# A change to a kernel

A Trainium2 kernel in Tile. Each change is traced through the code before it is run; then its result is given, and at the end why.

## The inputs

From the reference program:

~~~python
kernel_name = 'mk_sandwich_d1_jaxref_r4_ddaa05'
_drawn_inputs = setup_inputs
def setup_inputs(seed: int=0):
    np.random.seed(seed)
    _w = jnp.asarray
    def _L0_attn_setup():
        import jax, jax.numpy as jnp
        import numpy as np
        import math
        D_MODEL = 512
        N_HEADS = 16
        D_HEAD = 128
        BATCH = 2
        SEQ = 512
        key = jax.random.key(seed)
        ks = jax.random.split(key, 5)
        std = 0.02
        x = jax.random.normal(ks[0], (BATCH, SEQ, D_MODEL), dtype=jnp.float32)
        W_Q = std * jax.random.normal(ks[1], (N_HEADS, D_HEAD, D_MODEL), dtype=jnp.float32)
        W_K = std * jax.random.normal(ks[2], (N_HEADS, D_HEAD, D_MODEL), dtype=jnp.float32)
        W_V = std * jax.random.normal(ks[3], (N_HEADS, D_HEAD, D_MODEL), dtype=jnp.float32)
        W_O = std * jax.random.normal(ks[4], (N_HEADS, D_MODEL, D_HEAD), dtype=jnp.float32)
        return {'x': x, 'W_Q': W_Q, 'W_K': W_K, 'W_V': W_V, 'W_O': W_O}
    _L0_attn_in = _L0_attn_setup()
    def _L0_ffn_setup():
        import jax, jax.numpy as jnp
        import numpy as np
        D_MODEL = 512
        HIDDEN = int(2 * D_MODEL * 4 / 3)
        def ternary_quant(w):
            s = jnp.mean(jnp.abs(w))
            q = jnp.clip(jnp.round(w / s), -1.0, 1.0) * s
            return w + jax.lax.stop_gradient(q - w)
        key = jax.random.key(seed)
        k0, k1, k2, k3 = jax.random.split(key, 4)
        x = jax.random.normal(k0, (4, 1024, D_MODEL), dtype=jnp.float32)
        std_in = 1.0 / np.sqrt(D_MODEL)
        std_h = 1.0 / np.sqrt(HIDDEN)
        w1 = jax.random.uniform(k1, (HIDDEN, D_MODEL), jnp.float32, -std_in, std_in)
        w3 = jax.random.uniform(k2, (HIDDEN, D_MODEL), jnp.float32, -std_in, std_in)
        w2 = jax.random.uniform(k3, (D_MODEL, HIDDEN), jnp.float32, -std_h, std_h)
        return {'x': x, 'w1': w1, 'w3': w3, 'w2': w2}
    _L0_ffn_in = _L0_ffn_setup()
    _d = {'L0_attn_x': _L0_attn_in['x'], 'L0_attn_W_Q': _L0_attn_in['W_Q'], 'L0_attn_W_K': _L0_attn_in['W_K'], 'L0_attn_W_V': _L0_attn_in['W_V'], 'L0_attn_W_O': _L0_attn_in['W_O'], 'L0_ffn_w1': _L0_ffn_in['w1'], 'L0_ffn_w3': _L0_ffn_in['w3'], 'L0_ffn_w2': _L0_ffn_in['w2']}
    _x0 = _d['L0_attn_x']
    _d['L0_attn_x'] = jax.random.normal(jax.random.fold_in(jax.random.key(seed), 1), (2, 1024, 512), dtype=_x0.dtype)
    del _x0
    return _d
def setup_inputs(seed=0):
    import zlib
    import numpy as np
    out = dict(_drawn_inputs(seed))
    spreads = {}
    factors = {}
    for name, (base, spread) in spreads.items():
        noise = np.random.default_rng([zlib.crc32(name.encode()), seed]).standard_normal(out[name].shape)
        drawn = base * np.exp(spread * noise) if base else spread * noise
        out[name] = jnp.asarray(drawn.astype(out[name].dtype))
    for name, factor in factors.items():
        out[name] = (out[name] * factor).astype(out[name].dtype)
    return out
~~~

## The kernel

This version passes the check below.

~~~python
from contextlib import ExitStack
import concourse.bass as bass
import concourse.tile as tile
from concourse import mybir
from concourse.bass import ds, ts
from concourse.masks import make_identity
from concourse._compat import with_exitstack
FP = mybir.dt.float32
FR = mybir.dt.float32r
U16 = mybir.dt.uint16
AF = mybir.ActivationFunctionType
ALU = mybir.AluOpType
AX = mybir.AxisListType
PSUM = bass.MemoryType.PSUM
P = 128
EPS = 1e-5
MASKED = -1.0e9
KEPT = 3.0e38
@with_exitstack
def sandwich_kernel(
    ctx: ExitStack,
    tc: tile.TileContext,
    x: bass.AP,
    wq: bass.AP,
    wk: bass.AP,
    wv: bass.AP,
    wo: bass.AP,
    w1: bass.AP,
    w3: bass.AP,
    w2: bass.AP,
    out: bass.AP,
):
    nc = tc.nc
    B, S, D = x.shape
    NP = wq.shape[0]
    F = w1.shape[1]
    NC = D // P
    NT = S // P
    QB = 512
    QT = QB // P
    TB = 512
    NF = (F + P - 1) // P
    FL = F - (NF - 1) * P
    FC = 455
    NS = F // FC
    assert NS * FC == F and B == 2 and S == 2 * TB and NC == 4
    SCALE = 1.0 / float(P) ** 0.5
    const = ctx.enter_context(tc.tile_pool(name="const", bufs=1))
    ident = const.tile([P, P], FP, name="ident")
    make_identity(nc, ident)
    causal = const.tile([P, P], FP, name="causal")
    nc.gpsimd.memset(causal, KEPT)
    nc.gpsimd.affine_select(
        out=causal, in_=causal, compare_op=ALU.is_ge, fill=MASKED,
        base=0, pattern=[[-1, P]], channel_multiplier=1,
    )
    ones = const.tile([P, P], FP, name="ones")
    nc.gpsimd.memset(ones, 1.0)
    eps = const.tile([P, 1], FP, name="eps")
    nc.gpsimd.memset(eps, EPS)
    keep = ctx.enter_context(tc.tile_pool(name="keep", bufs=1))
    acc = keep.tile([P, NT, D], FP, name="acc")
    scales = [keep.tile([P, 3], FP, name=f"scales{k}") for k in range(3)]
    mv_in = [keep.tile([P, NT, 2], FP, name=f"mv_in{b}") for b in range(B)]
    mv_mid = [keep.tile([P, NT, 2], FP, name=f"mv_mid{b}") for b in range(B)]
    r_mid = [keep.tile([P, NT], FP, name=f"r_mid{b}") for b in range(B)]
    small = ctx.enter_context(tc.tile_pool(name="small", bufs=4))
    xblocks = ctx.enter_context(tc.tile_pool(name="xblocks", bufs=8))
    dram = ctx.enter_context(
        tc.tile_pool(name="dram", bufs=1, space=bass.MemoryType.DRAM)
    )
    mid0 = dram.tile([S, D], FP, name="mid0")
    def row_stats(mv, src):
        st = small.tile([P, nc.vector.BN_STATS_DIM], FP, name="bnst")
        nc.vector.bn_stats(out=st, in_=src)
        nc.vector.bn_aggr(out=mv, in_=st)
    def reciprocal_std(mv, n, r=None):
        if r is None:
            r = small.tile([P, n], FP, name="rstd", tag=f"rstd{n}")
        nc.scalar.activation(r, mv[:, :, 1], AF.Sqrt, bias=eps)
        nc.vector.reciprocal(r, r)
        return r
    def normalise(dst, src, mv, r, t):
        nc.vector.tensor_scalar(
            dst, src, mv[:, t, 0:1], r[:, t : t + 1], ALU.subtract, ALU.mult
        )
    def pieces(k):
        if k < 2:
            w = (w1, w3)[k]
            return [
                (w[ts(c, P), ts(j, FC)], P, FC) for c in range(NC) for j in range(NS)
            ]
        return [
            (w2[ds(c * P, P if c < NF - 1 else FL), :], P if c < NF - 1 else FL, D)
            for c in range(NF)
        ]
    def mean_abs_units(k, pool, psum_pool):
        todo = pieces(k)
        part = keep.tile([P, len(todo)], FP, name=f"part{k}")
        def one(n):
            src, rows, cols = todo[n]
            if n == 0:
                nc.gpsimd.memset(part, 0.0)
            raw = pool.tile([P, D], FP, name="xt")
            nc.sync.dma_start(raw[:rows, :cols], src)
            nc.vector.tensor_reduce(
                part[:rows, n : n + 1], raw[:rows, :cols], axis=AX.X, op=ALU.add,
                apply_absolute_value=True,
            )
        def last():
            tot = small.tile([P, 1], FP, name="wtot")
            nc.vector.tensor_reduce(tot, part, axis=AX.X, op=ALU.add)
            ps = psum_pool.tile([P, 512], FP, name="tr")
            nc.tensor.matmul(ps[:, 0:1], lhsT=ones, rhs=tot, start=True, stop=True)
            for i, f in enumerate((0.5, -0.5, 1.0)):
                nc.vector.tensor_scalar(
                    scales[k][:, i : i + 1], ps[:, 0:1], 1.0 / (D * F), f,
                    ALU.mult, ALU.mult,
                )
        return [lambda n=n: one(n) for n in range(len(todo))] + [last]
    def ternary(dst, w, sc, tmp):
        nc.gpsimd.tensor_scalar(tmp, w, sc[:, 1:2], None, ALU.is_lt)
        nc.vector.scalar_tensor_tensor(dst, w, sc[:, 0:1], tmp, ALU.is_gt, ALU.subtract)
    split = {}
    def split_unit(b, tb, t, stage, psum_pool, tag):
        if t == 0:
            split[b, tb] = [xblocks.tile([P, 2, TB], FR, name="xb") for _ in range(4)]
        bl = split[b, tb]
        tt = tb * QT + t
        xt = stage.tile([P, D], FP, name="xt")
        if b == 0:
            nc.sync.dma_start(xt, mid0[ts(tt, P), :])
            src = xt
        else:
            src = acc[:, tt, :]
        normalise(xt, src, mv_mid[b], r_mid[b], tt)
        ps = psum_pool.tile([P, NC, P], FP, name="trx", tag=tag)
        for c in range(NC):
            nc.tensor.transpose(ps[:, c, :], xt[:, ts(c, P)], ident)
        for h in range(2):
            hi, lo = bl[h][:, :, ts(t, P)], bl[2 + h][:, :, ts(t, P)]
            nc.scalar.copy(hi, ps[:, 2 * h : 2 * h + 2, :])
            nc.vector.tensor_tensor(lo, ps[:, 2 * h : 2 * h + 2, :], hi, ALU.subtract)
    with ExitStack() as att:
        ppool = att.enter_context(tc.tile_pool(name="p", bufs=2))
        wpool = att.enter_context(tc.tile_pool(name="w", bufs=6))
        cpool = att.enter_context(tc.tile_pool(name="c", bufs=2))
        qkpool = att.enter_context(tc.tile_pool(name="qk", bufs=2))
        vpool = att.enter_context(tc.tile_pool(name="v", bufs=2))
        hpool = att.enter_context(tc.tile_pool(name="half", bufs=2))
        htpool = att.enter_context(tc.tile_pool(name="halfT", bufs=4))
        ptpool = att.enter_context(tc.tile_pool(name="pt", bufs=2))
        zpool = att.enter_context(tc.tile_pool(name="z", bufs=2))
        tpool = att.enter_context(tc.tile_pool(name="t", bufs=3))
        xpool = att.enter_context(tc.tile_pool(name="x", bufs=3))
        ps_s = att.enter_context(tc.tile_pool(name="ps_s", bufs=2, space=PSUM))
        ps_t = att.enter_context(tc.tile_pool(name="ps_t", bufs=1, space=PSUM))
        ps_m = att.enter_context(tc.tile_pool(name="ps_m", bufs=3, space=PSUM))
        xs, blocks, r_in = {}, {}, {}
        def stats_unit(b, t):
            if b == 0:
                xt = acc[:, t, :]
            else:
                xt = xpool.tile([P, D], FP, name="xt")
            nc.sync.dma_start(xt, x[b, ts(t, P), :])
            row_stats(mv_in[b][:, t, :], xt)
        def std_unit(b, t0, n):
            if b not in r_in:
                r_in[b] = keep.tile([P, NT], FP, name=f"r_in{b}")
            reciprocal_std(mv_in[b][:, t0 : t0 + n, :], n, r_in[b][:, t0 : t0 + n])
        def block_unit(b, t):
            k, tl = divmod(t, QT)
            if tl == 0:
                blocks[b, k] = [xblocks.tile([P, 2, TB], FP, name="xb") for _ in range(2)]
            if b == 0:
                src = xt = acc[:, t, :]
            else:
                src = xt = xpool.tile([P, D], FP, name="xt")
                nc.sync.dma_start(xt, x[b, ts(t, P), :])
            normalise(xt, src, mv_in[b], r_in[b], t)
            ps = ps_t.tile([P, NC, P], FP, name="tr")
            for c in range(NC):
                nc.tensor.transpose(ps[:, c, :], xt[:, ts(c, P)], ident)
            for j in range(2):
                dst = blocks[b, k][j][:, :, ts(tl, P)]
                if b == 0 and j == 1:
                    nc.vector.tensor_copy(dst, ps[:, 2 * j : 2 * j + 2, :])
                else:
                    nc.scalar.copy(dst, ps[:, 2 * j : 2 * j + 2, :])
        def sums_unit(b):
            eng = nc.vector if b == 0 else nc.gpsimd
            (b11, b21), (b12, b22) = blocks[b, 0], blocks[b, 1]
            t1, t2, t3, t4 = (xblocks.tile([P, 2, TB], FP, name="xb") for _ in range(4))
            eng.tensor_tensor(t1, b12, b11, ALU.subtract)
            eng.tensor_tensor(t2, b22, t1, ALU.subtract)
            eng.tensor_tensor(t3, b22, b12, ALU.subtract)
            eng.tensor_tensor(t4, b21, t2, ALU.subtract)
            xs[b] = [b11, b21, b22, t4, t1, t2, t3]
        weights = {}
        def load_weight(kind, pr):
            w = wpool.tile([P, NC, 2 * P], FP, name="w_sb")
            if kind == 3:
                nc.sync.dma_start(w, wo[pr].rearrange("p h (c d) -> p (h c) d", c=2))
                weights[kind, pr] = w.rearrange("p (h c) d -> p h (c d)", h=2)
                return
            nc.sync.dma_start(w, (wq, wk, wv)[kind][pr])
            a11, a12 = w[:, 0:2, 0:P], w[:, 2:4, 0:P]
            a21, a22 = w[:, 0:2, P : 2 * P], w[:, 2:4, P : 2 * P]
            sums = cpool.tile([P, 4, 2, P], FP, name="sums")
            s1, s2, s3, s4 = (sums[:, k] for k in range(4))
            nc.gpsimd.tensor_tensor(s1, a21, a22, ALU.add)
            nc.gpsimd.tensor_tensor(s2, s1, a11, ALU.subtract)
            nc.gpsimd.tensor_tensor(s3, a11, a21, ALU.subtract)
            nc.gpsimd.tensor_tensor(s4, a12, s2, ALU.subtract)
            weights[kind, pr] = [a11, a12, s4, a22, s1, s2, s3]
        proj = {}
        def project_units(g, kind):
            b, pr = divmod(g, NP)
            held = {}
            def product(n, ps, start):
                a, bb = weights[kind, pr][n - 1], xs[b][n - 1]
                for c in range(2):
                    if kind < 2:
                        nc.tensor.matmul(
                            ps, lhsT=a[:, c, :], rhs=bb[:, c, :],
                            start=start and c == 0, stop=True, skip_group_check=True,
                        )
                        continue
                    for t in range(QT):
                        nc.tensor.matmul(
                            ps[:, ts(t, P)], lhsT=bb[:, c, ts(t, P)], rhs=a[:, c, :],
                            start=start and c == 0 and t == 0, stop=True,
                            skip_group_check=True,
                        )
            scale = SCALE if kind == 0 else 1.0
            def part(i, k):
                if kind < 2:
                    return proj[g, kind][:, i, ts(k, TB)]
                return proj[g, kind][:, ts(k, QT), ts(i, P)]
            def shaped(ps):
                return ps if kind < 2 else ps.rearrange("p (t e) -> p t e", t=QT)
            def copy(dst, ps):
                if kind == 0:
                    nc.scalar.mul(dst, ps, SCALE)
                else:
                    nc.scalar.copy(dst, ps)
            def keep_copy(name, ps):
                held[name] = tpool.tile([P, TB], FP, name="held")
                copy(held[name], ps)
            def plus(dst, ps, name):
                other = shaped(held[name])
                if kind == 0:
                    nc.vector.scalar_tensor_tensor(
                        dst, shaped(ps), SCALE, other, ALU.mult, ALU.add
                    )
                else:
                    nc.vector.tensor_tensor(dst, shaped(ps), other, ALU.add)
            def u1():
                if kind < 2:
                    proj[g, kind] = qkpool.tile([P, 2, S], FP, name=("q", "k")[kind])
                else:
                    proj[g, kind] = vpool.tile([P, NT, 2 * P], FP, name="v_sb")
                held["x"] = ps_m.tile([P, TB], FP, name="mm")
                product(1, held["x"], True)
                keep_copy("p1", held["x"])
            def u2():
                held["y"] = ps_m.tile([P, TB], FP, name="mm")
                product(2, held["y"], True)
                plus(part(0, 0), held["y"], "p1")
            def u3():
                product(6, held["x"], False)
                keep_copy("u2", held["x"])
            def u4():
                product(5, held["y"], True)
                keep_copy("p5", held["y"])
            def u5():
                product(7, held["x"], False)
                plus(part(1, 1), held["x"], "p5")
            def u6():
                product(3, held["y"], False)
                plus(part(0, 1), held["y"], "u2")
            def u7():
                product(4, held["x"], False)
                copy(part(1, 0), shaped(held["x"]))
            return [u1, u2, u3, u4, u5, u6, u7]
        zs = {}
        def output_units(g):
            b, pr = divmod(g, NP)
            def unit(t):
                ps = ps_m.tile([P, TB], FP, name="mm")
                for j in range(2):
                    nc.tensor.matmul(
                        ps, lhsT=zs[g][:, j, ts(t, P)], rhs=weights[3, pr][:, j, :],
                        start=(j == 0), stop=(j == 1),
                    )
                if pr == 0:
                    nc.vector.tensor_copy(acc[:, t, :], ps)
                else:
                    nc.vector.tensor_tensor(acc[:, t, :], ps, acc[:, t, :], ALU.add)
            return [lambda t=t: unit(t) for t in range(NT)]
        def scores(n, i):
            g, j = divmod(n, 2)
            qT, kT = proj[g, 0][:, j, :], proj[g, 1][:, j, :]
            L = (i + 1) * P
            s_ps = ps_s.tile([P, S], FP, name="s_ps")
            for k0 in range(0, L, 512):
                kl = min(512, L - k0)
                nc.tensor.matmul(
                    s_ps[:, ds(k0, kl)], lhsT=qT[:, ts(i, P)], rhs=kT[:, ds(k0, kl)],
                    start=True, stop=True,
                )
            nc.vector.tensor_tensor(
                s_ps[:, ts(i, P)], s_ps[:, ts(i, P)], causal, ALU.min
            )
            nm = small.tile([P, 1], FP, name="nm")
            nc.vector.tensor_reduce(
                nm, s_ps[:, :L], axis=AX.X, op=ALU.max, negate=True
            )
            p_sb = ppool.tile([P, S], FP, name="p_sb")
            rs = small.tile([P, 1], FP, name="rs")
            nc.scalar.activation(
                p_sb[:, :L], s_ps[:, :L], AF.Exp, bias=nm, accum_out=rs
            )
            ri = small.tile([P, 1], FP, name="ri")
            nc.vector.reciprocal(ri, rs)
            nc.vector.tensor_scalar(p_sb[:, :L], p_sb[:, :L], ri, None, ALU.mult)
            words = p_sb.bitcast(U16).rearrange("p (k two) -> p k two", two=2)
            turned = []
            for k, engine in ((0, "scalar"), (1, "gpsimd")):
                half = hpool.tile([P, S], U16, name="half", tag=f"half{k}")
                if engine == "scalar":
                    nc.scalar.copy(half[:, :L], words[:, :L, k])
                else:
                    nc.gpsimd.tensor_copy(half[:, :L], words[:, :L, k])
                halfT = htpool.tile([P, NT, P], U16, name="halfT", tag=f"halfT{k}")
                nc.sync.dma_start_transpose(halfT[:, 0 : i + 1, :], half[:, :L])
                turned.append(halfT)
            return turned
        pts = {}
        def join(i, turned):
            qb, il = divmod(i, QT)
            if il == 0:
                pts[qb] = [
                    ptpool.tile([P, QT, QB], FP, name="pt") for _ in range(qb + 1)
                ]
            for g in range(qb + 1):
                m = min(QT, i + 1 - g * QT)
                words = pts[qb][g].bitcast(U16).rearrange(
                    "p t (q two) -> p t q two", two=2
                )
                for k in range(2):
                    nc.vector.tensor_copy(
                        words[:, 0:m, ts(il, P), k],
                        turned[k][:, g * QT : g * QT + m, :],
                    )
        def values(n, qb):
            g, j = divmod(n, 2)
            if j == 0 and qb == 0:
                zs[g] = zpool.tile([P, 2, S], FP, name="zT")
            ps = ps_m.tile([P, TB], FP, name="mm")
            last = (qb + 1) * QT - 1
            for kt in range(last + 1):
                c0 = max(0, kt - qb * QT) * P
                nc.tensor.matmul(
                    ps[:, c0:QB],
                    lhsT=proj[g, 2][:, kt, ts(j, P)],
                    rhs=pts[qb][kt // QT][:, kt % QT, c0:QB],
                    start=(kt == 0),
                    stop=(kt == last),
                )
            nc.scalar.copy(zs[g][:, j, ts(qb, QB)], ps)
        def middle_units(b):
            mv = small.tile([P, NT, 2], FP, name="mv", tag="mv8")
            held = {}
            def first(t):
                row_stats(mv[:, t, :], acc[:, t, :])
                if t == NT - 1:
                    held["r"] = reciprocal_std(mv, NT)
            def second(t):
                xt = xpool.tile([P, D], FP, name="xt")
                nc.sync.dma_start(xt, x[b, ts(t, P), :])
                normalise(acc[:, t, :], acc[:, t, :], mv, held["r"], t)
                nc.vector.tensor_tensor(acc[:, t, :], acc[:, t, :], xt, ALU.add)
                row_stats(mv_mid[b][:, t, :], acc[:, t, :])
                if b == 0:
                    nc.sync.dma_start(mid0[ts(t, P), :], acc[:, t, :])
                if t == NT - 1:
                    reciprocal_std(mv_mid[b], NT, r_mid[b])
            return [lambda t=t: first(t) for t in range(NT)] + [
                lambda t=t: second(t) for t in range(NT)
            ]
        G = B * NP
        N = 2 * G
        for t in range(NT):
            stats_unit(0, t)
            if t % QT == QT - 1:
                std_unit(0, t + 1 - QT, QT)
        for kind in range(3):
            load_weight(kind, 0)
        for t in range(NT):
            block_unit(0, t)
        sums_unit(0)
        for kind in range(3):
            for u in project_units(0, kind):
                u()
        side = []
        for k in range(3):
            side += mean_abs_units(k, xpool, ps_t)
        side += [lambda t=t: stats_unit(1, t) for t in range(NT)]
        side += [lambda: std_unit(1, 0, NT)]
        order = [(n, i) for n in range(N) for i in range(NT)]
        live = {}
        def look(idx):
            if idx < len(order):
                live[order[idx]] = scores(*order[idx])
        AHEAD = 3
        for idx in range(AHEAD):
            look(idx)
        for n in range(N):
            g, j = divmod(n, 2)
            b, pr = divmod(g, NP)
            fill = [[], []]
            if j == 0:
                load_weight(3, pr)
                if g > 0:
                    fill[0] += output_units(g - 1)
                if g == NP - 1:
                    fill[0] += [lambda t=t: block_unit(1, t) for t in range(NT)]
                    fill[0] += [lambda: sums_unit(1)]
                if g + 1 < G:
                    load_weight(0, (g + 1) % NP)
                    fill[1] += project_units(g + 1, 0)
                if g == NP:
                    fill[1] += middle_units(0)
            else:
                if g + 1 < G:
                    load_weight(1, (g + 1) % NP)
                    fill[0] += project_units(g + 1, 1)
                    load_weight(2, (g + 1) % NP)
                    fill[1] += project_units(g + 1, 2)
                else:
                    fill[0] += [
                        lambda t=t: split_unit(0, 0, t, xpool, ps_t, "tr")
                        for t in range(QT)
                    ]
            for i in range(NT):
                todo = fill[i // QT]
                k = i % QT
                per = (len(todo) + QT - 1) // QT
                join(i, live.pop((n, i)))
                for u in todo[k * per : (k + 1) * per]:
                    u()
                look(n * NT + i + AHEAD)
                if i % QT == QT - 1:
                    values(n, i // QT)
                if i % 2 == 1 and side:
                    side.pop(0)()
        for u in output_units(G - 1):
            u()
        for u in middle_units(1):
            u()
    with ExitStack() as ffn:
        tpool = ffn.enter_context(tc.tile_pool(name="tern", bufs=1))
        rpool = ffn.enter_context(tc.tile_pool(name="r", bufs=4))
        gpool = ffn.enter_context(tc.tile_pool(name="g", bufs=3))
        spool = ffn.enter_context(tc.tile_pool(name="s", bufs=2))
        ypool = ffn.enter_context(tc.tile_pool(name="y", bufs=2))
        xpool = ffn.enter_context(tc.tile_pool(name="xf", bufs=4))
        ps_h = ffn.enter_context(tc.tile_pool(name="ps_h", bufs=2, space=PSUM))
        ps_y = ffn.enter_context(tc.tile_pool(name="ps_y", bufs=1, space=PSUM))
        t1 = [tpool.tile([P, NC, P], FR, name=f"t1_{f}") for f in range(NF)]
        t3 = [tpool.tile([P, NC, P], FR, name=f"t3_{f}") for f in range(NF)]
        t2 = [tpool.tile([P, D], FR, name=f"t2_{f}") for f in range(NF)]
        def ternary_in(f):
            fl = P if f < NF - 1 else FL
            for k, (w, t) in enumerate(((w1, t1), (w3, t3))):
                raw = rpool.tile([P, NC, P], FP, name="raw")
                nc.sync.dma_start(
                    raw[:, :, :fl],
                    w[:, ds(f * P, fl)].rearrange("(c p) f -> p c f", p=P),
                )
                tmp = rpool.tile([P, NC, P], FP, name="tmp")
                ternary(t[f][:, :, :fl], raw[:, :, :fl], scales[k], tmp[:, :, :fl])
        def ternary_out(f):
            fl = P if f < NF - 1 else FL
            raw = rpool.tile([P, D], FP, name="raw")
            nc.sync.dma_start(raw[:fl, :], w2[ds(f * P, fl), :])
            tmp = rpool.tile([P, D], FP, name="tmp")
            ternary(t2[f][:fl, :], raw[:fl, :], scales[2][:fl], tmp[:fl, :])
        gs, yps = {}, {}
        def hidden(b, tb, f):
            fl = P if f < NF - 1 else FL
            h1 = ps_h.tile([P, TB], FP, name="h1")
            h3 = ps_h.tile([P, TB], FP, name="h3")
            bl = split[b, tb]
            for ps, t in ((h1, t1[f]), (h3, t3[f])):
                for c in range(NC):
                    for k in range(2):
                        nc.tensor.matmul(
                            ps[:fl, :],
                            lhsT=t[:, c, :fl],
                            rhs=bl[2 * k + c // 2][:, c % 2, :],
                            start=(c == 0 and k == 0),
                            stop=(c == NC - 1 and k == 1),
                        )
            sl = spool.tile([P, TB], FP, name="sl")
            nc.scalar.activation(
                sl[:fl, :], h1[:fl, :], AF.Silu, scale=scales[0][:fl, 2:3]
            )
            g = spool.tile([P, TB], FP, name="g")
            nc.vector.scalar_tensor_tensor(
                g[:fl, :], h3[:fl, :], scales[1][:fl, 2:3], sl[:fl, :],
                ALU.mult, ALU.mult,
            )
            gh = gpool.tile([P, TB], FR, name="gh")
            nc.scalar.copy(gh[:fl, :], g[:fl, :])
            gl = gpool.tile([P, TB], FR, name="gl")
            nc.vector.tensor_tensor(gl[:fl, :], g[:fl, :], gh[:fl, :], ALU.subtract)
            gs[b, tb, f] = (gh, gl)
        def down(b, tb, f):
            fl = P if f < NF - 1 else FL
            if f == 0:
                yps[b, tb] = [ps_y.tile([P, D], FP, name=f"yp{t}") for t in range(QT)]
            for t in range(QT):
                for k, part in enumerate(gs[b, tb, f]):
                    nc.tensor.matmul(
                        yps[b, tb][t],
                        lhsT=part[:fl, ts(t, P)],
                        rhs=t2[f][:fl, :],
                        start=(f == 0 and k == 0),
                        stop=(f == NF - 1 and k == 1),
                    )
        def finish(b, tb):
            y = ypool.tile([P, QT, D], FP, name="y")
            mv = small.tile([P, QT, 2], FP, name="mvy", tag="mv4")
            for t in range(QT):
                nc.scalar.activation(
                    y[:, t, :], yps[b, tb][t], AF.Copy, scale=scales[2][:, 2:3]
                )
                row_stats(mv[:, t, :], y[:, t, :])
            r = reciprocal_std(mv, QT)
            for t in range(QT):
                tt = tb * QT + t
                normalise(y[:, t, :], y[:, t, :], mv, r, t)
                res = acc[:, tt, :]
                if b == 0:
                    res = xpool.tile([P, D], FP, name="res")
                    nc.sync.dma_start(res, mid0[ts(tt, P), :])
                nc.gpsimd.tensor_tensor(y[:, t, :], y[:, t, :], res, ALU.add)
                nc.sync.dma_start(out[b, ts(tt, P), :], y[:, t, :])
        steps = [(b, tb, f) for b in range(B) for tb in range(S // TB) for f in range(NF)]
        ternary_in(0)
        hidden(*steps[0])
        for n, (b, tb, f) in enumerate(steps):
            if n < NF:
                ternary_out(f)
                if f + 1 < NF:
                    ternary_in(f + 1)
            after = n // NF + 1
            if f in (2, 4, 6, 8) and after < len(steps) // NF:
                nb, ntb, _ = steps[after * NF]
                split_unit(nb, ntb, (f - 2) // 2, xpool, ps_h, "h1")
            if n + 1 < len(steps):
                hidden(*steps[n + 1])
            down(b, tb, f)
            if f == NF - 1:
                finish(b, tb)
def kernel(**inputs):
    import numpy as np
    import concourse.bacc as bacc
    from concourse.bass_utils import run_bass_kernel_spmd
    a = {k.replace("L0_", ""): np.asarray(v) for k, v in inputs.items()}
    x = a["attn_x"]
    H, E, D = a["attn_W_Q"].shape
    C = D // P
    def by_pair(w):
        w = w.reshape(H // 2, 2, E, C, P).transpose(0, 4, 3, 1, 2)
        return w.reshape(H // 2, P, C, 2 * E)
    arrays = {
        "x": x,
        "wq": by_pair(a["attn_W_Q"]),
        "wk": by_pair(a["attn_W_K"]),
        "wv": by_pair(a["attn_W_V"]),
        "wo": a["attn_W_O"].reshape(H // 2, 2, D, E).transpose(0, 3, 1, 2),
        "w1": a["ffn_w1"].T,
        "w3": a["ffn_w3"].T,
        "w2": a["ffn_w2"].T,
    }
    arrays = {k: np.ascontiguousarray(v) for k, v in arrays.items()}
    nc = bacc.Bacc("TRN2", target_bir_lowering=False, num_devices=1)
    args = [
        nc.dram_tensor(k, v.shape, mybir.dt.from_np(v.dtype), kind="ExternalInput").ap()
        for k, v in arrays.items()
    ]
    o = nc.dram_tensor("out", x.shape, FP, kind="ExternalOutput").ap()
    with tile.TileContext(nc) as tc:
        sandwich_kernel(tc, *args, o)
    r = run_bass_kernel_spmd(nc, [arrays], core_ids=[0])
    return r.results[0]["out"]
~~~

## The check

Each version is built for the chip and then run in the instruction-level simulator with its race detector on. The run must end, and the outputs must be finite and agree with the reference within bounds. A version can fail by a data race, a semaphore race, a deadlock, NaN or inf, wrong values, a read of memory that it has not written, or a refusal by the build. The simulator fills memory that was never written with NaN and refuses most reads of bytes that still belong to an earlier tile. Tile gives a tile its slot at its first write; tiles of one tag take their slots in the order in which the code first writes them, while other ready work may be reordered; a deadlock over slots is found when the kernel is built. The race detector takes semaphore waits and drains, with what follows from them, as order. Queue order serves between TensorE's matmuls and transposes, except in the row-tile case below; on another engine it does not order a compute instruction's write after an earlier compute instruction's read, whatever the distance. It also counts as data races, when nothing orders them, two engines on one PSUM bank and 32-partition quadrant, reads included; two matmuls from different row tiles of one tiling mode into one bank and quadrant; and two Pool instructions in which different Q7 cores both read or both write the same 16 partitions, the cores being counted from each operand's start partition. A wait on an engine's compute instruction covers its earlier compute instructions. Most reads of SBUF or PSUM bytes last written under another tensor's name are refused, padding included.

## Change 1, to the kernel above

~~~diff
--- before.py
+++ after.py
@@ -110,7 +110,7 @@
         def last():
             tot = small.tile([P, 1], FP, name="wtot")
             nc.vector.tensor_reduce(tot, part, axis=AX.X, op=ALU.add)
-            ps = psum_pool.tile([P, 512], FP, name="tr")
+            ps = psum_pool.tile([P, 512], FP, name="tr", tag="mm")
             nc.tensor.matmul(ps[:, 0:1], lhsT=ones, rhs=tot, start=True, stop=True)
             for i, f in enumerate((0.5, -0.5, 1.0)):
                 nc.vector.tensor_scalar(
@@ -149,13 +149,12 @@
         vpool = att.enter_context(tc.tile_pool(name="v", bufs=2))
         hpool = att.enter_context(tc.tile_pool(name="half", bufs=2))
         htpool = att.enter_context(tc.tile_pool(name="halfT", bufs=4))
-        ptpool = att.enter_context(tc.tile_pool(name="pt", bufs=2))
-        zpool = att.enter_context(tc.tile_pool(name="z", bufs=2))
+        ptpool = att.enter_context(tc.tile_pool(name="pt", bufs=3))
+        zpool = att.enter_context(tc.tile_pool(name="z", bufs=1))
         tpool = att.enter_context(tc.tile_pool(name="t", bufs=3))
         xpool = att.enter_context(tc.tile_pool(name="x", bufs=3))
         ps_s = att.enter_context(tc.tile_pool(name="ps_s", bufs=2, space=PSUM))
-        ps_t = att.enter_context(tc.tile_pool(name="ps_t", bufs=1, space=PSUM))
-        ps_m = att.enter_context(tc.tile_pool(name="ps_m", bufs=3, space=PSUM))
+        ps_m = att.enter_context(tc.tile_pool(name="ps_m", bufs=4, space=PSUM))
         xs, blocks, r_in = {}, {}, {}
         def stats_unit(b, t):
             if b == 0:
@@ -178,7 +177,7 @@
                 src = xt = xpool.tile([P, D], FP, name="xt")
                 nc.sync.dma_start(xt, x[b, ts(t, P), :])
             normalise(xt, src, mv_in[b], r_in[b], t)
-            ps = ps_t.tile([P, NC, P], FP, name="tr")
+            ps = ps_m.tile([P, NC, P], FP, name="tr", tag="mm")
             for c in range(NC):
                 nc.tensor.transpose(ps[:, c, :], xt[:, ts(c, P)], ident)
             for j in range(2):
@@ -325,33 +324,28 @@
             nc.vector.reciprocal(ri, rs)
             nc.vector.tensor_scalar(p_sb[:, :L], p_sb[:, :L], ri, None, ALU.mult)
             words = p_sb.bitcast(U16).rearrange("p (k two) -> p k two", two=2)
-            turned = []
-            for k, engine in ((0, "scalar"), (1, "gpsimd")):
-                half = hpool.tile([P, S], U16, name="half", tag=f"half{k}")
-                if engine == "scalar":
-                    nc.scalar.copy(half[:, :L], words[:, :L, k])
-                else:
-                    nc.gpsimd.tensor_copy(half[:, :L], words[:, :L, k])
-                halfT = htpool.tile([P, NT, P], U16, name="halfT", tag=f"halfT{k}")
-                nc.sync.dma_start_transpose(halfT[:, 0 : i + 1, :], half[:, :L])
-                turned.append(halfT)
-            return turned
+            half = hpool.tile([P, 2 * S], U16, name="half")
+            for k in range(2):
+                nc.gpsimd.tensor_copy(half[:, ds(k * L, L)], words[:, :L, k])
+            halfT = htpool.tile([P, 2 * NT, P], U16, name="halfT")
+            nc.sync.dma_start_transpose(halfT[:, 0 : 2 * (i + 1), :], half[:, : 2 * L])
+            return halfT
         pts = {}
-        def join(i, turned):
+        def join(n, i, turned):
             qb, il = divmod(i, QT)
             if il == 0:
-                pts[qb] = [
+                pts[n, qb] = [
                     ptpool.tile([P, QT, QB], FP, name="pt") for _ in range(qb + 1)
                 ]
             for g in range(qb + 1):
                 m = min(QT, i + 1 - g * QT)
-                words = pts[qb][g].bitcast(U16).rearrange(
+                words = pts[n, qb][g].bitcast(U16).rearrange(
                     "p t (q two) -> p t q two", two=2
                 )
                 for k in range(2):
                     nc.vector.tensor_copy(
                         words[:, 0:m, ts(il, P), k],
-                        turned[k][:, g * QT : g * QT + m, :],
+                        turned[:, ds(k * (i + 1) + g * QT, m), :],
                     )
         def values(n, qb):
             g, j = divmod(n, 2)
@@ -364,7 +358,7 @@
                 nc.tensor.matmul(
                     ps[:, c0:QB],
                     lhsT=proj[g, 2][:, kt, ts(j, P)],
-                    rhs=pts[qb][kt // QT][:, kt % QT, c0:QB],
+                    rhs=pts[n, qb][kt // QT][:, kt % QT, c0:QB],
                     start=(kt == 0),
                     stop=(kt == last),
                 )
@@ -405,11 +399,12 @@
                 u()
         side = []
         for k in range(3):
-            side += mean_abs_units(k, xpool, ps_t)
+            side += mean_abs_units(k, xpool, ps_m)
         side += [lambda t=t: stats_unit(1, t) for t in range(NT)]
         side += [lambda: std_unit(1, 0, NT)]
         order = [(n, i) for n in range(N) for i in range(NT)]
         live = {}
+        ready = []
         def look(idx):
             if idx < len(order):
                 live[order[idx]] = scores(*order[idx])
@@ -440,21 +435,26 @@
                     fill[1] += project_units(g + 1, 2)
                 else:
                     fill[0] += [
-                        lambda t=t: split_unit(0, 0, t, xpool, ps_t, "tr")
+                        lambda t=t: split_unit(0, 0, t, xpool, ps_m, "mm")
                         for t in range(QT)
                     ]
             for i in range(NT):
                 todo = fill[i // QT]
                 k = i % QT
                 per = (len(todo) + QT - 1) // QT
-                join(i, live.pop((n, i)))
-                for u in todo[k * per : (k + 1) * per]:
+                for u in todo[k * per : k * per + 2]:
+                    u()
+                if ready:
+                    values(*ready.pop())
+                for u in todo[k * per + 2 : (k + 1) * per]:
                     u()
                 look(n * NT + i + AHEAD)
+                join(n, i, live.pop((n, i)))
                 if i % QT == QT - 1:
-                    values(n, i // QT)
+                    ready.append((n, i // QT))
                 if i % 2 == 1 and side:
                     side.pop(0)()
+        values(*ready.pop())
         for u in output_units(G - 1):
             u()
         for u in middle_units(1):
~~~

### Trace

1. The hunks, in order.
- `last()`: the `ps` tile moves to tag "mm" of whichever pool is passed.
- Pools: `pt` bufs 2→3, `z` bufs 2→1, `ps_t` removed, `ps_m` bufs 3→4.
- `block_unit`: the transpose target moves to `ps_m`, tag "mm".
- `scores`: two halves become one `half` [P, 2S] U16, both filled on gpsimd; one `halfT` [P, 2NT, P]; one DMA transpose.
- `join`: takes `n`, `pts` keyed (n, qb), reads `turned[:, k*(i+1)+g*QT ...]`.
- `values`: reads `pts[n, qb]`.
- `mean_abs_units` and `split_unit` get `ps_m`.
- Main loop: `values` is deferred by one trip through `ready`; `join` comes after the fill units and `look`; a final `values` follows the loop.

2. PSUM banks. `s_ps` is [P,1024] fp32 = 4 KiB = 2 banks, times 2 bufs = 4. `ps_m` has 4 bufs of one bank; "tr" [P,4,128] fp32 is 2 KiB, one bank. The total is 8 of 8. In the FFN phase `ps_h` 2 tags × 2 + `ps_y` 4 = 8, unchanged. It fits.

3. SBUF growth, bytes per partition. Old half: two tags × 2 × 2048 = 8192; new: 2 × 4096 = 8192. Old halfT: 2 tags × 4 × 2048 = 16384; new 4 × 4096 = 16384. `pt`: 4·512·4 = 8192 each, one more. `z`: 2·1024·4 = 8192 each, one fewer. The net change is zero, so the space total stands as in the passing version.

4. Transpose layout. Is `halfT[:, 0:2(i+1), :]` from `half[:, :2L]` right? With L=(i+1)·128, column block m of `half` lands in halfT[:, m, :]. Half k occupies columns kL..kL+L, which are blocks k(i+1)..k(i+1)+i. `join` reads `ds(k*(i+1)+g*QT, m)`, m = min(4, i+1-4g). For i=5, g=1, k=1: start 6+4=10, m=2, blocks 10, 11, the last of 12. For i=0: blocks 0 and 1. For i=7, k=1, g=1: 8+4=12, m=4, to 16 = 2NT. Every index is written before it is read. The dtype is 2-byte, 128 partitions, SBUF destination, issued from sync only, which meets the Trainium skill's DMA transpose constraints (page on DMA); one stream, so no second transposing queue. The transposes count 2(i+1) blocks up to 16, and widths stay multiples of 128.

5. Two gpsimd copies into `half`, consecutive: disjoint column ranges, each core on its own partitions, starting at partition 0. Both read the same partitions with the same core mapping, so no two different cores touch one group of 16. The U16 source reads stride 2 in SBUF; legal for Pool. U16 copy is exact; the old code copied half 1 in the same way.

6. `pt` slots, 3. Tile allocation in code order: qb=0 takes 1, qb=1 takes 2. For n: trip i=0 `join` writes pts[n,0][0]. `values(n,0)` is queued at i=3 and runs at i=4 before that trip's `join`. At i=4, `join` writes two tiles of qb=1: first writes after values(n,0) in code. At n+1, i=0: values(n,1) is run before `join(n+1,0)`. So in code order each group's last read precedes the next group's first writes, and at most 2+1=3 tiles are needed with overlap. Does a release depend on anything later? No.

7. Are causal gaps of pt ever read? In `values`, kt in the diagonal group reads `c0:QB` with c0=(kt-qb*4)*128; column block il ≥ kt-4qb. `join(i)` writes rows 0:m with m = il+1 for the diagonal group, so row kt is written for il ≥ kt. For g<qb all four rows are written. Every read is covered. The deferred `values` comes after join i=3 (or 7), so all four il exist.

8. `z` with one buffer: zs[g] [P,2,S] is first written in `values(2g, 0)`, at i=4 of n=2g (popped there). Its last reads are `output_units(g)`, placed in `fill[0]` of n=2(g+1). fill[0] covers i=0..3, per = 8/4 = 2, so all 8 finish by i=3 when alone. The next zs is first written at i=4 of n=2(g+1), after them in code. What about trip i=0? `output_units(g)` reads zs[g][:, j, ts(t)] for t=0,1 at k=0 through `todo[0:2]`, run before `ready.pop()` there. The pending entry is (2g+1, 1), which writes zs[g][:, 1, 512:1024].

9. Does that precede its readers? Units t=0,1 read columns 0..255, written by values(·,0). Units t=4..7 read columns 512.., at i=2,3 with per=2, after trip 0. At g==NP-1 (n=14): fill[0] = 8 output + 8 block + 1 sums = 17, per = 5. Trip 0: `todo[0:2]` = t=0,1, then values, then t=2,3,4. t=4 reads column 512, written by values just before. Correct. Trip 1: t=5,6,7. All finish before i=4.

10. g==NP, n=16: fill[0] = 8 output units of g=7, finishing at i=3; fill[1] = 7 project + 16 middle = 23, per 6, from i=4. `middle_units(0)` needs acc complete: yes. Trip 4: `todo[0:2]`, values(16,0), then the rest. The next acc write is by output_units(8) at n=18, after middle second(7). Trip 7 takes index 18..22, complete.

11. After the loop: `ready` holds (31,1); values(31,1) then output_units(15). Correct. In loop each trip pops at most one, and only one is ever queued.

12. `proj` slots: qk pool "q" bufs 2; proj[g+1,0] first written at n=2g, i=4; `scores` of g−1 ended long before. `v_sb` bufs 2: proj[g+1,2] first written at n=2g+1, i=4, i.e. `fill[1]` trip 4, u1 within `todo[0:2]`. It takes the slot of proj[g−1,2], last read by values(2g−1,1), popped at n=2g, i=0. Fine. `k`: written from n=2g+1 i=0; q,k of g+1 must be ready before scores at look idx AHEAD: scores(2g+2,0) is at n=2g+1, i=5. k units are done by i=3. Same as before.

13. "mm" slots, now 4, with deadlock as the question. Projection holds x and y across units; u1 allocates x, u2 y. Between units come `values` (one mm), side's `last` (one), block/split (one). At most x, y plus one temporary, which is freed by its own later copies. With 4 slots no cycle: each temporary's consumers need only things earlier in code. Does the projection x accumulation with `start=False` survive? It is its own tile, own bank; products 1→6→7→4 on x remain in order, and the flags clear only that bank. The interleaved `values` uses another slot.

14. `live` depth: `look` precedes `join` now, so scores i+3 are emitted while i, i+1, i+2 remain unjoined: four `halfT` alive, bufs 4. The fourth takes the slot of i−1, already joined earlier in code. Fits exactly. `half` bufs 2 and p_sb bufs 2 are consumed within their own `scores`. `s_ps` likewise. `small` tags nm, rs, ri are consumed within.

15. DMA queue order on sync: the transpose for i+3 waits for join(i−1) on vector, in code earlier. Queue heads wait only for earlier code, so no cycle.

16. `split_unit` at n=31 uses `ps_m`,"mm" with name "trx": 4 units, all i=0..3 (per = 1, so the slice of two runs t=1, 2 and 3 twice); mid0 for batch 0 is written in middle second at n=16. xblocks slots: 8; xs[1] has all 7 tiles, last read by project_units(15,2) at n=29. `split[0,0]` needs 4; freed by then. mean_abs `last` writes one column with `start=True`, and reads only `ps[:, 0:1]`.

17. Bank collisions: bank-sharing across tiles does not occur, and Tile orders same-bank accesses of one tile. The old "tr" drains by scalar and vector are unchanged in kind.

18. Nothing found fails. The riskiest access is the single-buffered `zT`, closed by per=2 output units ending at i=3 before values at i=4; next is `halfT` with four live, closed by `join(n, i, live.pop((n, i)))` of the previous trip. The forecast is a pass.

Verdict before the run: it passes the check (chance of passing: 86 in 100).

### Result

The version passed the check.

## Why change 1 passed

A near version read memory that it had not written, or went out of bounds:

~~~text
RuntimeError: Attempt to read data for sbuf tensor zT_3882 (id: 893) accessed memory that's potentially conflicting with
  - zT_3330 (line 353, id: 762)
~~~

From that version to this one:

~~~diff
--- before.py
+++ after.py
@@ -443,8 +443,10 @@
                 k = i % QT
                 per = (len(todo) + QT - 1) // QT
-                for u in todo[k * per : (k + 1) * per]:
+                for u in todo[k * per : k * per + 2]:
                     u()
                 if ready:
                     values(*ready.pop())
+                for u in todo[k * per + 2 : (k + 1) * per]:
+                    u()
                 look(n * NT + i + AHEAD)
                 join(n, i, live.pop((n, i)))
~~~

The tightest place is `zs[g]` at the start of n = 14. Deferral leaves (13, 1) in `ready`, so `values(13, 1)` has yet to write `zs[6][:, 1, 512:1024]` when n = 14 begins. There g == NP-1, so `fill[0]` holds 8 output units, 8 block units and `sums_unit(1)`: 17 units, `per` = 5. Trip 0 therefore covers output units t = 0 to 4, and t = 4 reads columns 512 to 639 of both j.

The slice `todo[k * per : k * per + 2]` lets t = 0 and 1 run first, which read columns 0 to 255; then `values(*ready.pop())` writes the missing half, and t = 2, 3, 4 follow.

The near version ran all five units before `values`. Unit t = 4 then read j = 1 columns not yet written under the new name. With `zpool` at one buffer those bytes were last written by an earlier `zT`, which matches `zT_3882` conflicting with `zT_3330`. The message does not give g, so n = 14 is likely; by the code it is the one place where `per` exceeds 2 with output units waiting. In the other pairs the output units run with `per` = 2, where both versions agree on their order with `values`.

The deciding rule, that most reads of bytes last written under another tensor's name are refused, comes from the message and the check. The kernel before the change ran `values` in its own trip, so nothing was pending.

On a chip. No chip run of this version is shown, and a pass in the simulator leaves that open.

The trace in hindsight. These two details are off, and neither bears on the result. Step 12 gives the first write of `proj[g+1,2]` to `u1`, which only makes the tile; `u2` writes it first, also within `todo[0:2]`. Step 13 puts block and split units between projection units, but they stand in `fill[0]` of n = 14 and n = 31, where no projection is open. Step 9 decided it: it recounted `per` = 5 at n = 14 and placed `values` between t = 1 and t = 4, which reads column 512. Step 8 gave the slot side, with the eight units done by i = 3 and the next `zT` first written at i = 4. The pass settles the open doubts in simulation: the block order of the merged transpose in step 4, three `pt` slots in step 6, the four "mm" slots in step 13 and four live `halfT` in step 14. Step 4's block order was taken without a printed rule for the builder's transpose.

To carry over. When a write is deferred into a later loop trip that also runs a variable number of reader units, count the units in the trip with the largest list, and check that none reads the pending part before the write.
